# A change to a kernel

A Trainium2 kernel in raw Bass. Each change is traced through the code before it is run; then its result is given, and at the end why.

## The inputs

From the reference program:

~~~python
kernel_name = 'mk_flamingo_gated_d1_seqx_r8_0cec83'
~~~

The reference program's inputs, by name, type and shape:

~~~text
x: float32 [16, 128, 128]
ctx_1024: float32 [16, 128, 128]
fside_BxS2_0: float32 [16, 128]
g_xattn: float32 [1]
g_ffn: float32 [1]
L0_xattn_Wq: float32 [128, 128]
L0_xattn_bq: float32 [128]
L0_xattn_Wk: float32 [128, 128]
L0_xattn_bk: float32 [128]
L0_xattn_Wv: float32 [128, 128]
L0_xattn_bv: float32 [128]
L0_xattn_Wo: float32 [128, 128]
L0_xattn_bo: float32 [128]
L0_xattn_alpha_pos: float32 [16]
L0_xattn_alpha_neg: float32 [16]
L0_xattn_gamma: float32 []
L0_xattn_delta: float32 []
L0_ffn_Wqkv: float32 [6, 128, 3072]
L0_ffn_q_scale: float32 [6, 64]
L0_ffn_k_scale: float32 [6, 64]
L0_ffn_Wo: float32 [6, 1024, 128]
L0_ffn_ln_g: float32 [6, 128]
L0_ffn_ln_b: float32 [6, 128]
L0_ffn_W1: float32 [6, 128, 682]
L0_ffn_b1: float32 [6, 682]
L0_ffn_W2: float32 [6, 341, 128]
L0_ffn_b2: float32 [6, 128]
~~~

## The kernel

This version passes the check below. Parts that the changes do not touch are left out, as marked.

~~~python
from contextlib import ExitStack
import concourse.bass as bass
import numpy as np
from concourse import mybir
f32 = mybir.dt.float32
f32r = mybir.dt.float32r
ALU = mybir.AluOpType
ACT = mybir.ActivationFunctionType
AX = mybir.AxisListType.X
NB, NT, D = 16, 128, 128
H, DH = 16, 64
HALF = DH // 2
LAYERS = 6
# ... lines 14 to 18 left out
XH, XD = 16, 8
GH = 4
NG = H // GH
FG = 4
NF = NB // FG
# ... lines 24 to 27 left out
QK_AT = [0, 1, 3, 5]
V_AT = [2, 4]
def build(nc, t):
    ctx = ExitStack()
    with ctx:
        ctx.enter_context(nc.allow_non_contiguous_dma(reason="small vectors laid along the partitions"))
        def sb(name, shape, dt=f32):
            return ctx.enter_context(nc.sbuf_tensor(name, shape, dt))
# ... lines 36 to 40 left out
        ident = sb("ident", [128, 128])
# ... lines 42 to 46 left out
        eps = sb("eps", [128, 1])
# ... lines 48 to 61 left out
        square = sb("square", [128, 2, 512])
        by_cos = sb("by_cos", [128, 2, 512])
        by_sin = sb("by_sin", [128, 2, 512])
# ... lines 65 to 70 left out
        v = [sb(f"v{i}", [128, H, DH + 1]) for i in range(2)]
        s_sb = sb("s_sb", [128, 2, GH, NT])
        row_max = sb("row_max", [128, 2, GH])
        p_sb = sb("p_sb", [128, 2, GH, NT])
        p_T = sb("p_T", [128, 2, GH, NT])
# ... lines 76 to 82 stand in the diff
        xb_col = sb("xb_col", [128, 2])
        xb_row = sb("xb_row", [128, 2, D])
# ... lines 85 to 94 left out
        x_in = sb("x_in", [128, 2, D])
        c_in = sb("c_in", [128, 2, D])
# ... lines 97 to 101 left out
        d_pos = sb("d_pos", [128, 2, NT])
        d_neg = sb("d_neg", [128, 2, NT])
# ... lines 104 to 113 stand in the diff
        f_lo = sb("f_lo", [128, 2, 512], f32r)
        gelu = sb("gelu", [128, 2, 512])
        frac_k = xn
# ... lines 117 to 119 left out
        proj_ps = [bank("proj_ps0"), bank("proj_ps1")]
        tr_ps = bank("tr_ps")
        pt_ps = bank("pt_ps")
# ... lines 123 to 128 stand in the diff
        ld_wo = sem("ld_wo")
        ld_w2 = sem("ld_w2")
# ... lines 131 to 133 left out
        w_split = sem("w_split")
# ... lines 135 to 137 left out
        param_ready = sem("param_ready")
# ... lines 139 to 141 left out
        tr_evac = sem("tr_evac")
# ... lines 143 to 145 left out
        squared = sem("squared")
        rotated = sem("rotated")
# ... lines 148 to 153 left out
        v_ready = sem("v_ready")
        s_full = sem("s_full")
        masked = sem("masked")
# ... lines 157 to 160 left out
        pt_evac = sem("pt_evac")
        pv_full = sem("pv_full")
        recip_done = sem("recip_done")
        att_ready = sem("att_ready")
# ... lines 165 to 169 left out
        xs_ready = sem("xs_ready")
        stat_done = sem("stat_done")
        var_ready = sem("var_ready")
        log_done = sem("log_done")
        rstd_ready = sem("rstd_ready")
        xn_ready = sem("xn_ready")
# ... lines 176 to 180 left out
        gelu_done = sem("gelu_done")
        h_ready = sem("h_ready")
        fy_full = sem("fy_full")
        z_ready = sem("z_ready")
# ... lines 185 to 220 left out
        def tile_of(ap, n, lo=0, hi=D):
            return ap[:, bass.ds(n, 1), lo:hi].rearrange("p a b -> p (a b)")
        def flat(ap):
            return ap.rearrange("p a b -> p (a b)")
        def layer_slots(eng_fori, L, slot):
            T0 = L * NB
            slot(T0, 0, 0, first=True, behind=0)
            slot(T0 + 1, 1, 1, behind=1)
            with eng_fori(0, (NB - 4) // 2) as pair:
                n = pair * 2 + 2
                slot(T0 + n, n, 0)
                slot(T0 + n + 1, n + 1, 1)
            slot(T0 + NB - 2, NB - 2, 0, last_front=True)
            slot(T0 + NB - 1, NB - 1, 1, front_on=False)
        @block.sync
        def _(sp):
# ... lines 237 to 303 left out
            sp.wait_ge(ld_w, 16 * (LAYERS + 1))
            sp.wait_ge(ld_w1, 16 * (LAYERS + 1))
            sp.wait_ge(ld_wo, 16 * (LAYERS + 1))
            sp.wait_ge(ld_w2, 48 + 64 * LAYERS)
# ... lines 308 to 310 left out
        def _(pe):
# ... lines 312 to 317 left out
            pe.sem_inc(ft_full, NF)
            pe.sem_inc(gate_full, 3 * NF)
            pe.sem_inc(a_full, 3 * NF)
            pe.sem_inc(fy_full, NF)
            pe.wait_ge(const_ld, N_CONST)
            pe.wait_ge(setup_done, 2)
            def x_transpose(T, behind=2):
# ... lines 325 to 339 stand in the diff
                    pe.wait_ge(v_ready, T * 2 + 1)
# ... lines 341 to 347 stand in the diff
            def qk_transpose(T, c, after_x=False):
                pe.wait_ge(qk_ready, T * 4 + (c + 1))
                pe.wait_ge(tr_evac, T * 4 + c)
                if after_x:
                    pe.wait_ge(zt_evac, T + 2)
                for j in range(4):
                    mm = pe.transpose(tr_ps[:, 128 * j:128 * j + 128], qk[:, c, 128 * j:128 * j + 128], ident[:])
                mm.then_inc(tr_full, 1)
            def scores(T, par, g):
                pe.wait_ge(tr_evac, T * 4 + (2 * (g // 2) + 2))
                pe.wait_ge(masked, T * 4 + g)
                for j in range(GH):
                    pair, row = 2 * g + j // 2, 64 * (j % 2)
                    mm = pe.matmul(s_ps[:, j % 2, NT * (j // 2):NT * (j // 2 + 1)], q_T[par][row:row + 64, pair, :],
                                   k_T[par][row:row + 64, pair, :], start=True, stop=True)
                mm.then_inc(s_full, 1)
            def p_transpose(T, g, first=False):
                pe.wait_ge(p_ready, T * 4 + (g + 1))
                if not first:
                    pe.wait_ge(pt_evac, T * 4 + g)
                for j in range(GH):
                    mm = pe.transpose(pt_ps[:, 128 * j:128 * j + 128], p_sb[:, g % 2, j, :], ident[:])
                mm.then_inc(pt_full, 1)
            def values(T, par, g):
                pe.wait_ge(pt_evac, T * 4 + (g + 1))
                pe.wait_ge(v_ready, T * 2 + 2)
                pe.wait_ge(att_ready, T * 4 + g)
                for j in range(GH):
                    mm = pe.matmul(pv_ps[:, (DH + 1) * j:(DH + 1) * (j + 1)], p_T[:, g % 2, j, :],
                                   v[par][:, GH * g + j, :], start=True, stop=True)
                mm.then_inc(pv_full, 1)
            def att_transpose(T, i):
                pe.wait_ge(att_ready, T * 4 + (2 * i + 2))
                pe.wait_ge(ot_evac, T * 2 + i)
                if i == 0:
                    pe.wait_ge(xs_ready, T * 2)
                for j in range(4):
                    mm = pe.transpose(y_ps[:, 128 * j:128 * j + 128],
                                      att[:, 8 * i + 2 * j:8 * i + 2 * j + 2, :].rearrange("p a b -> p (a b)"), ident[:])
                mm.then_inc(ot_full, 1)
            def out_project(T, L):
                pe.wait_ge(ld_wo, L * 16)
                pe.wait_ge(ot_evac, T * 2 + 2)
                for c in range(8):
                    mm = pe.matmul(y_ps[:, 0:D], att_T[:, c, :], wo[:, c, :], start=(c == 0), stop=(c == 7))
                mm.then_inc(y_full, 1)
            def shift_state(T, src):
                pe.wait_ge(z_attn, T + 1)
                pe.matmul(y_ps[:, 0:D // 2], shift[:], src, start=True, stop=True).then_inc(sh_full, 1)
            def x_setup():
                pe.wait_ge(xw_ld, 64)
                for i in range(4):
                    mm = pe.transpose(pt_ps[:, 128 * i:128 * i + 128], xw_raw[:, i], ident[:])
# ... lines 401 to 422 left out
            def x_values(T, par, g, first=False):
# ... lines 424 to 427 left out
                for j in range(GH):
                    mm = pe.matmul(pv_ps[:, (XD + 1) * j:(XD + 1) * (j + 1)], p_T[:, g % 2, j, :],
                                   xv[:, par, GH * g + j, :], start=True, stop=True)
                mm.then_inc(pv_full, 1)
            def x_out(T):
                pe.wait_ge(att_ready, T * 4 + 4)
                pe.transpose(y_ps[:, 0:128], x_att[:].rearrange("p h d -> p (h d)"), ident[:]).then_inc(xo_full, 1)
# ... lines 435 to 437 left out
            def x_slot(T, par, first=False, front_on=True):
# ... lines 439 to 454 left out
                p_transpose(T, 2)
# ... lines 456 to 464 left out
            with pe.Fori(0, NB // 2 - 1) as pair:
# ... lines 466 to 468 left out
            p_transpose(NB - 1, 3)
            x_values(NB - 1, 1, 2)
# ... lines 471 to 539 stand in the diff
                    if c == 0:
                        pe.wait_ge(f_split, F + 1)
                    pe.wait_ge(w1_split, L)
                    for half, ps, full, free in ((1, proj_ps[0], gate_full, gelu_done), (0, proj_ps[1], a_full, h_ready)):
                        col = slice(half * FI + 128 * c, half * FI + 128 * c + FC[c])
                        pe.wait_ge(free, F * 3 + c)
                        o = ps[0:FC[c], :]
# ... lines 547 to 549 left out
                def f_down(j):
                    F = L * NF + j
                    pe.wait_ge(ld_w2, L * 64 - 16)
                    pe.wait_ge(h_ready, F * 3 + 3)
                    pe.wait_ge(z_ready, F + 12)
                    for i in range(FG):
                        for c in range(3):
                            k = FC[c] + (c == 2)
# ... lines 558 to 596 stand in the diff
            act.sem_inc(zt_evac, NB)
            act.sem_inc(squared, 4 * NB)
            act.sem_inc(inv_log, 4 * NB)
            act.sem_inc(inv_ready, 4 * NB)
            act.sem_inc(v_ready, 2 * NB)
            act.sem_inc(ot_evac, 2 * NB)
            act.sem_inc(log_done, NB)
            act.sem_inc(rstd_ready, NB)
            act.sem_inc(ft_evac, NF)
            act.sem_inc(gelu_done, 3 * NF)
            act.preload_act_table_set("natural_log_exp_and_others")
            act.wait_ge(setup_done, 2)
            act.wait_ge(const_ld, N_CONST)
            def x_out(T):
                act.wait_ge(zt_full, T + 1)
                half = D // 2
                for dst in (x_all, x_hi):
# ... lines 614 to 623 stand in the diff
                act.wait_ge(inv_log, T * 4 + (c + 1))
                act.activation(inv_norm[:, c, :], log_sq[:, c, :], ACT.Exp, scale=-0.5).then_inc(inv_ready, 1)
            def qk_out(T, par, c):
                act.wait_ge(tr_full, T * 4 + (c + 1))
# ... lines 628 to 636 stand in the diff
                if not first:
                    act.wait_ge(pt_full, T * 4 + (g - 1))
                act.activation(flat(p_sb[:, g % 2]), flat(s_sb[:, g % 2]), ACT.Exp).then_inc(p_ready, 1)
            def p_out(T, g):
                act.wait_ge(pt_full, T * 4 + (g + 1))
                act.activation(flat(p_T[:, g % 2]), pt_ps[:], ACT.Copy).then_inc(pt_evac, 1)
# ... lines 643 to 653 stand in the diff
            act.wait_ge(xw_full, 1)
            act.activation(flat(xw_T[:]), pt_ps[:], ACT.Copy).then_inc(xw_evac, 1)
            act.wait_ge(xvar_ready, 1)
            act.activation(x_log[:], x_mv[:, :, 1], ACT.Ln, bias=eps[:]).then_inc(xlog_done, 1)
            act.wait_ge(xlog_done, 1)
            act.activation(x_rstd[:], x_log[:], ACT.Exp, scale=-0.5).then_inc(xrstd_ready, 1)
            act.wait_ge(scalar_ready, 1)
            def x_inputs_out(T):
                act.wait_ge(xt_full, T + 1)
                act.activation(flat(xc_T[:]), tr_ps[:, 0:256], ACT.Copy).then_inc(xt_evac, 1)
            def x_qk_out(T, par):
# ... lines 665 to 667 left out
                act.activation(xq[:, par], proj_ps[0][:, 0:128], ACT.Identity, bias=q_scale[:, 1:2], scale=q_scale[:, 0:1])
                act.activation(xk[:], proj_ps[0][:, 128:256], ACT.Identity, bias=xb_col[:, 1:2]).then_inc(xqk_out, 1)
            def x_att_out(T):
                act.wait_ge(xo_full, T + 1)
                act.activation(x_att_T[:], y_ps[:, 0:128], ACT.Copy).then_inc(xo_evac, 1)
            def x_slot(T, par, first=False, front_on=True):
# ... lines 674 to 683 left out
                exps(T, 2)
                p_out(T, 2)
                if front_on:
                    x_qk_out(T + 1, 1 - par)
                exps(T, 3)
# ... lines 689 to 691 left out
            with act.Fori(0, NB // 2 - 1) as pair:
# ... lines 693 to 695 left out
            p_out(NB - 1, 3)
            x_att_out(NB - 1)
            act.wait_ge(xvar_ready, 2)
# ... lines 699 to 767 stand in the diff
                    F = L * NF + j
                    act.wait_ge(gate_full, F * 3 + (c + 1))
                    if j or c == 2:
                        act.wait_ge(h_ready, F * 3 + (c - 1))
# ... lines 772 to 804 stand in the diff
            dve.sem_inc(summed, 4 * NB)
            dve.sem_inc(norm_ready, 4 * NB)
            dve.sem_inc(z_attn, NB)
            dve.sem_inc(xs_ready, 2 * NB)
            dve.sem_inc(stat_done, NB)
            dve.sem_inc(var_ready, NB)
            dve.sem_inc(xn_ready, NB)
            dve.sem_inc(h_ready, 3 * NF)
            dve.sem_inc(z_staged, NB)
            dve.memset(eps[:], LN_EPS)
            for i in range(2):
                dve.memset(v[i][:, :, DH], 1.0)
# ... lines 817 to 820 left out
            for i in range(4):
                last = dve.tensor_tensor(tab[:, i], qk_scale[:, i // 2],
                                         rot[:, i, :].unsqueeze(1).to_broadcast([128, LAYERS, DH]), ALU.mult)
            last.then_inc(setup_done, 1)
            dve.wait_ge(setup_done, 2)
            def w_round(k, L1):
                col = slice(INNER * k, INNER * (k + 1))
                dve.tensor_copy(w_hi[:, col], w_raw[:, col]).then_inc(w_hi_done, 1)
# ... lines 829 to 844 stand in the diff
            def clamp_norm(T, c):
# ... lines 846 to 857 left out
            def sums_inverse(T, g):
                dve.wait_ge(pv_full, T * 4 + (g + 1))
                o = pv_ps[:, 0:GH * (DH + 1)].rearrange("p (h d) -> p h d", d=DH + 1)
                dve.reciprocal(inv_sum[:], o[:, :, DH]).then_inc(recip_done, 1)
# ... lines 862 to 867 left out
            def x_moments(src, time):
                for b in range(NB):
                    last = dve.bn_stats(x_st[:, b], src[:, b])
                last.then_inc(xstat_done, 1)
                dve.wait_ge(xstat_done, time)
                for b in range(NB):
                    last = dve.bn_aggr(x_mv[:, b], x_st[:, b])
# ... lines 875 to 977 left out
            for b in range(NB):
                dve.tensor_scalar(z[:, b], x_res[:, b], x_mv[:, b, 0:1], x_rstd[:, b:b + 1],
                                  ALU.subtract, ALU.mult).then_inc(z_ready, 1)
            def stage(T, n, groups_done):
# ... lines 982 to 1015 stand in the diff
                    mask(T, g)
                    row_maxima(T, g)
                    if front_on:
                        times_cos(T + 1, g, L - 1)
                        times_sin(T + 1, g, L - 1)
# ... lines 1021 to 1025 left out
                    if stats_ready is not None:
                        dve.wait_ge(stat_done, stats_ready)
                    if norm_on:
                        normalise(Tn, gn)
                def slot(T, n, par, first=False, behind=2, front_on=True, last_front=False):
                    if behind >= 2:
# ... lines 1032 to 1054 stand in the diff
                        dve.tensor_scalar(param[:], params[:, bass.ds(L - 1, 1), :].rearrange("p a b -> p (a b)"), 1.0, None,
                                          ALU.mult).then_inc(param_ready, 1)
                layer_slots(dve.Fori, L, slot)
                def f_gate(j, c):
                    F = L * NF + j
                    dve.wait_ge(gelu_done, F * 3 + (c + 1))
                    dve.wait_ge(a_full, F * 3 + (c + 1))
                    m = FC[c]
                    dve.scalar_tensor_tensor(h_T[j % 2][c][0:m, :], proj_ps[1][0:m, :], param[0:m, 2 + c:3 + c],
                                             gelu[0:m, (3 * j + c) % 2, :], ALU.add, ALU.mult).then_inc(h_ready, 1)
                def f_add(j):
                    F = L * NF + j
                    dve.wait_ge(fy_full, F + 1)
                    zg = flat(z[:, FG * j:FG * j + FG, :])
                    dve.tensor_tensor(zg, zg, s_ps[:, 0], ALU.add).then_inc(z_ready, 1)
                T, n = L * NB + NB, NB
# ... lines 1071 to 1108 stand in the diff
        def _(pool):
            pool.sem_inc(qk_added, 4 * NB)
            pool.sem_inc(qk_ready, 4 * NB)
            pool.sem_inc(x_split, NB)
            pool.sem_inc(f_split, NF)
            pool.memset(params[:], 0.0).then_inc(params_clear, 1)
            def w_rest(k, done):
                pool.wait_ge(w_hi_done, done)
                col = slice(INNER * k, INNER * (k + 1))
                pool.tensor_tensor(w_lo[:, col], w_raw[:, col], w_hi[:, col].bitcast(f32), ALU.subtract).then_inc(w_split, 1)
            for k in range(3):
                w_rest(k, k + 1)
            def split_x(T):
                pool.wait_ge(zt_evac, T + 1)
                pool.tensor_tensor(x_lo[:], x_all[:], x_hi[:].bitcast(f32), ALU.subtract).then_inc(x_split, 1)
            def add_rotated(T, c):
                pool.wait_ge(rotated, T * 4 + (c + 1))
                pool.wait_ge(tr_full, T * 4 + (c - 3))
                pool.tensor_tensor(heads(qk[:, c, :]), heads(by_cos[:, c % 2, :]),
                                   heads(by_sin[:, c % 2, :])[:, :, ::-1, :], ALU.add).then_inc(qk_added, 1)
# ... lines 1129 to 1142 left out
            def x_bias_pos(T, par, g, first=False):
# ... lines 1144 to 1146 left out
                pool.tensor_tensor(bias_pos[:, g % 2], d_pos[:, par].unsqueeze(1).to_broadcast([128, GH, NT]),
                                   alpha[:, 0, GH * g:GH * g + GH].unsqueeze(2).to_broadcast([128, GH, NT]),
                                   ALU.mult).then_inc(bias_ready, 1)
# ... lines 1150 to 1164 left out
            x_slot(0, 0, first=True)
            with pool.Fori(0, NB // 2 - 1) as pair:
# ... lines 1167 to 1180 stand in the diff
                        if g == 0:
                            scale_rotated(T, 3)
# ... lines 1183 to 1196 stand in the diff
                layer_slots(pool.Fori, L, slot)
                for j in range(NF):
                    F = L * NF + j
# ... lines 1200 to 1206 stand in the diff
    inv_freq = (one(1.0) / one(10000.0) ** (half / one(DH))).astype(np.float32)
    pos = np.arange(NT, dtype=np.float32)
    freqs = pos[:, None] * inv_freq[None, :]
    base = (half + one(0.4 * DH)) / one(1.4 * DH)
    power = (pos - NT // 2) / one(WINDOW // 2)
    scale = base[None, :] ** power[:, None]
    cos, sin = np.cos(freqs), np.sin(freqs)
    rot = np.zeros((NT, 4, DH), np.float32)
    for i, s in ((0, QK_SCALE * scale), (2, 1.0 / scale)):
# ... lines 1216 to 1243 left out
~~~

## The check

Each version is built for the chip and then run in the instruction-level simulator with its race detector on. The run must end, and the outputs must be finite and agree with the reference within bounds. A version can fail by a data race, a semaphore race, a deadlock, NaN or inf, wrong values, a read of memory that it has not written, or a refusal by the build. The simulator fills memory that was never written with NaN and refuses most reads of bytes that still belong to an earlier tile.

## Change 1, to the kernel above

~~~diff
--- before.py
+++ after.py
@@ -76,7 +76,7 @@
         inv_sum = sb("inv_sum", [128, GH])
         att = sb("att", [128, H, DH])
         att_T = sb("att_T", [128, INNER // 128, NT])
-        xs = sb("xs", [128, D])
+        xs = sb("xs", [128, 2, D])
         x_res = sb("x_res", [128, NB, D])
         xw_raw = sb("xw_raw", [128, 4, D])
         xw_T = sb("xw_T", [128, 4, D])
@@ -104,10 +104,10 @@
         bias_neg = sb("bias_neg", [128, GH, NT])
         x_att = sb("x_att", [128, XH, XD])
         x_att_T = sb("x_att_T", [128, NT])
-        stats = sb("stats", [128, 6])
-        mean_var = sb("mean_var", [128, 2])
-        log_var = sb("log_var", [128, 1])
-        rstd = sb("rstd", [128, 1])
+        stats = sb("stats", [128, 2, 6])
+        mean_var = sb("mean_var", [128, 2, 2])
+        log_var = sb("log_var", [128, 2])
+        rstd = sb("rstd", [128, 2])
         xn = sb("xn", [128, NB, D])
         f_all = sb("f_all", [128, 2, 512])
         f_hi = sb("f_hi", [128, 2, 512], f32r)
@@ -123,6 +123,7 @@
         s_ps = ctx.enter_context(nc.psum_tensor("s_ps", [128, 2, 512], f32))
         pv_ps = bank("pv_ps")
         y_ps = bank("y_ps")
+        first_ps = [pv_ps, y_ps]
         const_ld = sem("const_ld")
         ld_w = sem("ld_w")
         ld_w1 = sem("ld_w1")
@@ -325,15 +326,10 @@
                 pe.wait_ge(z_staged, T + 1)
                 pe.wait_ge(tr_evac, T * 4 - behind)
                 pe.transpose(tr_ps[:, 0:128], z_stage[:], ident[:]).then_inc(zt_full, 1)
-            def project(T, m, boundary=None):
+            def project(T, m, layer_first=False):
                 if m == 0:
                     pe.wait_ge(x_split, T + 1)
-                    if boundary is None:
-                        pe.wait_ge(v_ready, T * 2)
-                    else:
-                        pe.wait_ge(gelu_done, boundary * 12)
-                        pe.wait_ge(h_ready, boundary * 12)
-                        pe.wait_ge(w_split, boundary * 3)
+                    pe.wait_ge(v_ready, T * 2)
                 elif m == 1:
                     pe.wait_ge(rotated, T * 4)
                 elif m == 4:
@@ -341,7 +337,7 @@
                 else:
                     pe.wait_ge(rotated, T * 4 + (1, 2, None, 3)[m - 2])
                 col = slice(CHUNK_COL[m], CHUNK_COL[m] + 512)
-                ps = proj_ps[m % 2]
+                ps = (first_ps if layer_first else proj_ps)[m % 2]
                 pe.matmul(ps[:], x_hi[:], w_hi[:, col], start=True, stop=False)
                 pe.matmul(ps[:], x_hi[:], w_lo[:, col], start=False, stop=False)
                 pe.matmul(ps[:], x_lo[:], w_hi[:, col], start=False, stop=True).then_inc(proj_full, 1)
@@ -471,69 +467,30 @@
             x_values(NB - 1, 1, 3)
             x_out(NB - 1)
             x_out_project(NB - 1)
-            def front_rest(T):
-                for m in (2, 3, 4):
-                    project(T, m)
+            def first_chunk(T, L, m):
+                if m == 0:
+                    pe.wait_ge(w_split, L * 3)
+                    pe.wait_ge(att_ready, T * 4)
+                    pe.wait_ge(xs_ready, T * 2)
+                project(T, m, layer_first=True)
+            def first_transposes(T):
                 qk_transpose(T, 0)
-                project(T, 5)
                 qk_transpose(T, 1)
                 x_transpose(T + 1)
                 qk_transpose(T, 2, after_x=True)
             x_transpose(NB, behind=0)
-            project(NB, 0, boundary=1)
-            project(NB, 1)
-            front_rest(NB)
+            for m in range(6):
+                first_chunk(NB, 1, m)
+            first_transposes(NB)
             with pe.Fori(1, LAYERS + 1) as L:
-                def slot(T, n, par, first=False, behind=2, front_on=True, last_front=False):
-                    scores(T, par, 0)
-                    if front_on:
-                        project(T + 1, 0)
-                    if behind >= 1:
-                        p_transpose(T - 1, 3)
-                        values(T - 1, 1 - par, 2)
-                    if behind >= 2:
-                        shift_state(T - 2, tile_of(z, n - 2, D // 2))
-                    qk_transpose(T, 3)
-                    scores(T, par, 1)
-                    if front_on:
-                        project(T + 1, 1)
-                    p_transpose(T, 0)
-                    if behind >= 1:
-                        values(T - 1, 1 - par, 3)
-                        att_transpose(T - 1, 0)
-                    if front_on:
-                        project(T + 1, 2)
-                        qk_transpose(T + 1, 0)
-                    scores(T, par, 2)
-                    if front_on:
-                        project(T + 1, 3)
-                    p_transpose(T, 1)
-                    values(T, par, 0)
-                    if behind >= 1:
-                        att_transpose(T - 1, 1)
-                    if front_on:
-                        project(T + 1, 4)
-                        qk_transpose(T + 1, 1)
-                    scores(T, par, 3)
-                    if front_on:
-                        project(T + 1, 5)
-                        if not last_front:
-                            x_transpose(T + 2)
-                    p_transpose(T, 2)
-                    values(T, par, 1)
-                    if behind >= 1:
-                        out_project(T - 1, L)
-                    if front_on:
-                        qk_transpose(T + 1, 2, after_x=not last_front)
-                layer_slots(pe.Fori, L, slot)
-                def f_transpose(j):
+                def f_transpose(j, ps=pt_ps):
                     F = L * NF + j
                     pe.wait_ge(xn_ready, L * NB + (FG * j + FG))
                     pe.wait_ge(ft_evac, F)
                     if j == 0:
-                        pe.wait_ge(pt_evac, (L * NB + NB) * 4)
+                        pe.wait_ge(tr_evac, (L * NB + NB) * 4)
                     for i in range(FG):
-                        mm = pe.transpose(pt_ps[:, 128 * i:128 * i + 128], xn[:, FG * j + i, :], ident[:])
+                        mm = pe.transpose(ps[:, 128 * i:128 * i + 128], xn[:, FG * j + i, :], ident[:])
                     mm.then_inc(ft_full, 1)
                 def f_up(j, c):
                     F = L * NF + j
@@ -558,39 +515,88 @@
                             mm = pe.matmul(s_ps[:, 0, 128 * i:128 * i + 128], h_T[j % 2][c][0:k, 128 * i:128 * i + 128],
                                            w2[0:k, c, :], start=(c == 0), stop=(c == 2))
                     mm.then_inc(fy_full, 1)
+                def slot(T, n, par, first=False, behind=2, front_on=True, last_front=False):
+                    if first:
+                        pe.wait_ge(z_ready, L * NF + (NB - NF))
+                    scores(T, par, 0)
+                    if front_on:
+                        project(T + 1, 0)
+                    if behind >= 1:
+                        p_transpose(T - 1, 3)
+                        values(T - 1, 1 - par, 2)
+                    if behind >= 2:
+                        shift_state(T - 2, tile_of(z, n - 2, D // 2))
+                    qk_transpose(T, 3)
+                    scores(T, par, 1)
+                    if front_on:
+                        project(T + 1, 1)
+                    p_transpose(T, 0)
+                    if behind >= 1:
+                        values(T - 1, 1 - par, 3)
+                        att_transpose(T - 1, 0)
+                    if front_on:
+                        project(T + 1, 2)
+                        qk_transpose(T + 1, 0)
+                    scores(T, par, 2)
+                    if front_on:
+                        project(T + 1, 3)
+                    p_transpose(T, 1)
+                    values(T, par, 0)
+                    if behind >= 1:
+                        att_transpose(T - 1, 1)
+                    if front_on:
+                        project(T + 1, 4)
+                        qk_transpose(T + 1, 1)
+                    scores(T, par, 3)
+                    if front_on:
+                        project(T + 1, 5)
+                        if not last_front:
+                            x_transpose(T + 2)
+                    p_transpose(T, 2)
+                    values(T, par, 1)
+                    if behind >= 1:
+                        out_project(T - 1, L)
+                    if front_on:
+                        qk_transpose(T + 1, 2, after_x=not last_front)
+                    else:
+                        f_transpose(0, tr_ps)
+                layer_slots(pe.Fori, L, slot)
                 T, n = L * NB + NB, NB
                 p_transpose(T - 1, 3)
                 values(T - 1, 1, 2)
+                f_up(0, 0)
                 shift_state(T - 2, tile_of(z, n - 2, D // 2))
-                f_transpose(0)
                 values(T - 1, 1, 3)
-                f_up(0, 0)
                 f_transpose(1)
+                f_up(0, 1)
                 att_transpose(T - 1, 0)
-                f_up(0, 1)
+                f_up(0, 2)
                 att_transpose(T - 1, 1)
-                f_up(0, 2)
+                f_up(1, 0)
                 out_project(T - 1, L)
-                f_up(1, 0)
-                shift_state(T - 1, tile_of(z, n - 1, D // 2))
                 f_down(0)
                 f_up(1, 1)
+                shift_state(T - 1, tile_of(z, n - 1, D // 2))
                 f_transpose(2)
                 f_up(1, 2)
+                x_transpose(T, behind=0)
                 f_up(2, 0)
                 f_down(1)
                 f_transpose(3)
                 f_up(2, 1)
+                first_chunk(T, L + 1, 0)
                 f_up(2, 2)
-                x_transpose(T, behind=0)
+                first_chunk(T, L + 1, 1)
                 f_up(3, 0)
                 f_down(2)
+                first_chunk(T, L + 1, 2)
                 f_up(3, 1)
+                first_chunk(T, L + 1, 3)
                 f_up(3, 2)
-                project(T, 0, boundary=L + 1)
-                project(T, 1)
+                first_chunk(T, L + 1, 4)
+                first_chunk(T, L + 1, 5)
                 f_down(3)
-                front_rest(T)
+                first_transposes(T)
         @block.scalar
         def _(act):
             act.sem_inc(tr_evac, 4 * NB)
@@ -614,10 +620,10 @@
                     act.activation(dst[0:half, :], tr_ps[0:half, 0:NT], ACT.Copy)
                     last = act.activation(dst[half:D, 1:NT], tr_ps[half:D, 0:NT - 1], ACT.Copy)
                 last.then_inc(zt_evac, 1)
-            def square_chunk(T, c):
+            def square_chunk(T, c, ps=proj_ps):
                 act.wait_ge(proj_full, T * 6 + (QK_AT[c] + 1))
                 act.wait_ge(summed, T * 4 + (c - 1))
-                act.activation(square[:, c % 2, :], proj_ps[QK_AT[c] % 2][:], ACT.Square).then_inc(squared, 1)
+                act.activation(square[:, c % 2, :], ps[QK_AT[c] % 2][:], ACT.Square).then_inc(squared, 1)
             def norms(T, c):
                 act.wait_ge(norm_ready, T * 4 + (c + 1))
                 act.activation(log_sq[:, c, :], sumsq[:, c, :], ACT.Ln).then_inc(inv_log, 1)
@@ -628,9 +634,9 @@
                 dst = (q_T, k_T)[c % 2][par]
                 i = c // 2
                 act.activation(flat(dst[:, 4 * i:4 * i + 4, :]), tr_ps[:], ACT.Copy).then_inc(tr_evac, 1)
-            def v_out(T, par, i):
+            def v_out(T, par, i, ps=proj_ps):
                 act.wait_ge(proj_full, T * 6 + (V_AT[i] + 1))
-                act.activation(v[par][:, 8 * i:8 * i + 8, 0:DH], proj_ps[V_AT[i] % 2][:].rearrange("p (h d) -> p h d", d=DH),
+                act.activation(v[par][:, 8 * i:8 * i + 8, 0:DH], ps[V_AT[i] % 2][:].rearrange("p (h d) -> p h d", d=DH),
                                ACT.Copy).then_inc(v_ready, 1)
             def exps(T, g, first=False):
                 act.wait_ge(centered, T * 4 + (g + 1))
@@ -643,11 +649,11 @@
             def att_out(T, i):
                 act.wait_ge(ot_full, T * 2 + (i + 1))
                 act.activation(flat(att_T[:, 4 * i:4 * i + 4, :]), y_ps[:], ACT.Copy).then_inc(ot_evac, 1)
-            def ln_std(T):
+            def ln_std(T, par):
                 act.wait_ge(var_ready, T + 1)
-                act.activation(log_var[:], mean_var[:, 1:2], ACT.Ln, bias=eps[:]).then_inc(log_done, 1)
+                act.activation(log_var[:, par:par + 1], mean_var[:, par, 1:2], ACT.Ln, bias=eps[:]).then_inc(log_done, 1)
                 act.wait_ge(log_done, T + 1)
-                act.activation(rstd[:], log_var[:], ACT.Exp, scale=-0.5).then_inc(rstd_ready, 1)
+                act.activation(rstd[:, par:par + 1], log_var[:, par:par + 1], ACT.Exp, scale=-0.5).then_inc(rstd_ready, 1)
             act.wait_ge(bc_ld, N_BC)
             act.activation(tanh_g[:], gates[:, 2:4], ACT.Tanh).then_inc(tanh_done, 1)
             act.preload_act_table_set("natural_log_exp_and_others")
@@ -699,69 +705,29 @@
             act.activation(x_log[:], x_mv[:, :, 1], ACT.Ln, bias=eps[:]).then_inc(xlog_done, 1)
             act.wait_ge(xlog_done, 2)
             act.activation(x_rstd[:], x_log[:], ACT.Exp, scale=-0.5).then_inc(xrstd_ready, 1)
-            def front_rest(T):
-                square_chunk(T, 0)
-                square_chunk(T, 1)
-                act.preload_act_table_set("natural_log_exp_and_others")
-                norms(T, 0)
-                v_out(T, 0, 0)
-                square_chunk(T, 2)
-                norms(T, 1)
-                v_out(T, 0, 1)
+            def first_out(T):
+                for c in range(3):
+                    norms(T, c)
                 qk_out(T, 0, 0)
-                square_chunk(T, 3)
-                norms(T, 2)
                 qk_out(T, 0, 1)
                 x_out(T + 1)
                 qk_out(T, 0, 2)
             x_out(NB)
-            front_rest(NB)
+            square_chunk(NB, 0, first_ps)
+            square_chunk(NB, 1, first_ps)
+            v_out(NB, 0, 0, first_ps)
+            square_chunk(NB, 2, first_ps)
+            v_out(NB, 0, 1, first_ps)
+            square_chunk(NB, 3, first_ps)
+            first_out(NB)
             with act.Fori(1, LAYERS + 1) as L:
-                def slot(T, n, par, first=False, behind=2, front_on=True, last_front=False):
-                    norms(T, 3)
-                    if front_on:
-                        square_chunk(T + 1, 0)
-                    if behind >= 1:
-                        p_out(T - 1, 3)
-                    qk_out(T, par, 3)
-                    exps(T, 0)
-                    if front_on:
-                        norms(T + 1, 0)
-                        square_chunk(T + 1, 1)
-                    p_out(T, 0)
-                    if front_on:
-                        qk_out(T + 1, 1 - par, 0)
-                    exps(T, 1)
-                    if behind >= 1:
-                        att_out(T - 1, 0)
-                    if front_on:
-                        norms(T + 1, 1)
-                        v_out(T + 1, 1 - par, 0)
-                        square_chunk(T + 1, 2)
-                    p_out(T, 1)
-                    if behind >= 2:
-                        ln_std(T - 2)
-                    if front_on:
-                        qk_out(T + 1, 1 - par, 1)
-                    exps(T, 2)
-                    if behind >= 1:
-                        att_out(T - 1, 1)
-                    if front_on:
-                        norms(T + 1, 2)
-                        v_out(T + 1, 1 - par, 1)
-                        square_chunk(T + 1, 3)
-                        if not last_front:
-                            x_out(T + 2)
-                    p_out(T, 2)
-                    if front_on:
-                        qk_out(T + 1, 1 - par, 2)
-                    exps(T, 3)
-                layer_slots(act.Fori, L, slot)
-                def f_out(j):
+                def f_out(j, ps=pt_ps):
                     F = L * NF + j
                     act.wait_ge(ft_full, F + 1)
+                    if j == 0:
+                        act.wait_ge(param_ready, L)
                     for dst in (f_all, f_hi):
-                        last = act.activation(dst[:, j % 2, :], pt_ps[:], ACT.Identity,
+                        last = act.activation(dst[:, j % 2, :], ps[:], ACT.Identity,
                                               bias=param[:, 1:2], scale=param[:, 0:1])
                     last.then_inc(ft_evac, 1)
                 def f_gelu(j, c):
@@ -772,33 +738,81 @@
                     m = FC[c]
                     act.activation(gelu[0:m, (3 * j + c) % 2, :], proj_ps[0][0:m, :], ACT.Gelu,
                                    bias=param[0:m, 5 + c:6 + c]).then_inc(gelu_done, 1)
+                def slot(T, n, par, first=False, behind=2, front_on=True, last_front=False):
+                    norms(T, 3)
+                    if front_on:
+                        square_chunk(T + 1, 0)
+                    if behind >= 1:
+                        p_out(T - 1, 3)
+                    qk_out(T, par, 3)
+                    exps(T, 0)
+                    if front_on:
+                        norms(T + 1, 0)
+                        square_chunk(T + 1, 1)
+                    p_out(T, 0)
+                    if front_on:
+                        qk_out(T + 1, 1 - par, 0)
+                    exps(T, 1)
+                    if behind >= 1:
+                        att_out(T - 1, 0)
+                    if front_on:
+                        norms(T + 1, 1)
+                        v_out(T + 1, 1 - par, 0)
+                        square_chunk(T + 1, 2)
+                    p_out(T, 1)
+                    if behind >= 2:
+                        ln_std(T - 2, par)
+                    if front_on:
+                        qk_out(T + 1, 1 - par, 1)
+                    exps(T, 2)
+                    if behind >= 1:
+                        att_out(T - 1, 1)
+                    if front_on:
+                        norms(T + 1, 2)
+                        v_out(T + 1, 1 - par, 1)
+                        square_chunk(T + 1, 3)
+                        if not last_front:
+                            x_out(T + 2)
+                    p_out(T, 2)
+                    if front_on:
+                        qk_out(T + 1, 1 - par, 2)
+                    exps(T, 3)
+                    if not front_on:
+                        f_out(0, tr_ps)
+                layer_slots(act.Fori, L, slot)
                 T = L * NB + NB
                 p_out(T - 1, 3)
-                act.wait_ge(param_ready, L)
-                f_out(0)
-                ln_std(T - 2)
                 act.preload_act_table_set("gelu_and_others")
                 f_gelu(0, 0)
                 f_out(1)
+                f_gelu(0, 1)
                 att_out(T - 1, 0)
-                f_gelu(0, 1)
+                f_gelu(0, 2)
                 att_out(T - 1, 1)
-                f_gelu(0, 2)
                 f_gelu(1, 0)
                 f_gelu(1, 1)
                 f_out(2)
                 f_gelu(1, 2)
                 act.preload_act_table_set("natural_log_exp_and_others")
-                ln_std(T - 1)
+                ln_std(T - 2, 0)
+                ln_std(T - 1, 1)
                 act.preload_act_table_set("gelu_and_others")
+                x_out(T)
                 f_gelu(2, 0)
                 f_out(3)
                 f_gelu(2, 1)
+                square_chunk(T, 0, first_ps)
                 f_gelu(2, 2)
-                x_out(T)
-                for c in range(3):
-                    f_gelu(3, c)
-                front_rest(T)
+                square_chunk(T, 1, first_ps)
+                f_gelu(3, 0)
+                v_out(T, 0, 0, first_ps)
+                f_gelu(3, 1)
+                square_chunk(T, 2, first_ps)
+                f_gelu(3, 2)
+                act.preload_act_table_set("natural_log_exp_and_others")
+                v_out(T, 0, 1, first_ps)
+                square_chunk(T, 3, first_ps)
+                first_out(T)
         @block.vector
         def _(dve):
             dve.sem_inc(rotated, 4 * NB)
@@ -829,16 +843,16 @@
             dve.wait_ge(ld_w, 16)
             for k in range(3):
                 w_round(k, 0)
-            def by_table(T, c, layer, i, dst):
-                ps = proj_ps[QK_AT[c] % 2][:].rearrange("p (h d) -> p h d", d=DH)
+            def by_table(T, c, layer, i, dst, banks):
+                ps = banks[QK_AT[c] % 2][:].rearrange("p (h d) -> p h d", d=DH)
                 tb = tab[:, 2 * (c % 2) + i, bass.ds(layer, 1), :].to_broadcast([128, 8, DH])
                 return dve.tensor_tensor(dst[:, c % 2, :].rearrange("p (h d) -> p h d", d=DH), ps, tb, ALU.mult)
-            def times_cos(T, c, layer):
+            def times_cos(T, c, layer, banks=proj_ps):
                 dve.wait_ge(squared, T * 4 + (c + 1))
                 dve.wait_ge(qk_added, T * 4 + (c - 1))
-                by_table(T, c, layer, 0, by_cos)
-            def times_sin(T, c, layer):
-                by_table(T, c, layer, 1, by_sin).then_inc(rotated, 1)
+                by_table(T, c, layer, 0, by_cos, banks)
+            def times_sin(T, c, layer, banks=proj_ps):
+                by_table(T, c, layer, 1, by_sin, banks).then_inc(rotated, 1)
             def sum_squares(T, c):
                 dve.tensor_reduce(sumsq[:, c, :], square[:, c % 2, :].rearrange("p (h d) -> p h d", d=DH),
                                   AX, ALU.add).then_inc(summed, 1)
@@ -982,34 +996,33 @@
                 dve.wait_ge(z_ready, groups_done)
                 dve.wait_ge(zt_full, T)
                 dve.tensor_scalar(z_stage[:], tile_of(z, n), 1.0, None, ALU.mult).then_inc(z_staged, 1)
-            def chunk(T, c, layer):
-                times_cos(T, c, layer)
-                times_sin(T, c, layer)
+            def first_chunk(T, c, layer):
+                times_cos(T, c, layer, first_ps)
+                times_sin(T, c, layer, first_ps)
                 sum_squares(T, c)
                 clamp_norm(T, c)
             stage(NB, 0, NB)
             for c in range(4):
-                chunk(NB, c, 0)
-                if c == 2:
-                    stage(NB + 1, 1, NB)
+                first_chunk(NB, c, 0)
+            stage(NB + 1, 1, NB)
             with dve.Fori(1, LAYERS + 1) as L:
                 def add_out(T, n):
                     dve.wait_ge(y_full, T + 1)
                     zt = tile_of(z, n)
                     dve.tensor_tensor(zt, zt, y_ps[:, 0:D], ALU.add).then_inc(z_attn, 1)
-                def ln_stats(T, n):
+                def ln_stats(T, n, par):
                     zt = tile_of(z, n, 0, D // 2)
                     dve.wait_ge(sh_full, T + 1)
-                    dve.tensor_scalar(xs[:, 0:D // 2], zt, 1.0, None, ALU.mult).then_inc(xs_ready, 1)
-                    dve.tensor_copy(xs[:, D // 2:D], y_ps[:, 0:D // 2]).then_inc(xs_ready, 1)
+                    dve.tensor_scalar(xs[:, par, 0:D // 2], zt, 1.0, None, ALU.mult).then_inc(xs_ready, 1)
+                    dve.tensor_copy(xs[:, par, D // 2:D], y_ps[:, 0:D // 2]).then_inc(xs_ready, 1)
                     dve.wait_ge(xs_ready, T * 2 + 2)
-                    dve.bn_stats(stats[:], xs[:]).then_inc(stat_done, 1)
-                def ln_variance(T):
-                    dve.bn_aggr(mean_var[:], stats[:]).then_inc(var_ready, 1)
-                def ln_apply(T, n):
+                    dve.bn_stats(stats[:, par], xs[:, par]).then_inc(stat_done, 1)
+                def ln_variance(T, par):
+                    dve.bn_aggr(mean_var[:, par], stats[:, par]).then_inc(var_ready, 1)
+                def ln_apply(T, n, par):
                     dve.wait_ge(rstd_ready, T + 1)
-                    dve.tensor_scalar(tile_of(xn, n), xs[:],
-                                      mean_var[:, 0:1], rstd[:], ALU.subtract, ALU.mult).then_inc(xn_ready, 1)
+                    dve.tensor_scalar(tile_of(xn, n), xs[:, par],
+                                      mean_var[:, par, 0:1], rstd[:, par:par + 1], ALU.subtract, ALU.mult).then_inc(xn_ready, 1)
                 def step(T, g, behind=2, front_on=True, stats_ready=None):
                     Tn, gn = (T, g - 2) if g >= 2 else (T - 1, g + 2)
                     norm_on = g >= 2 or behind >= 1
@@ -1032,23 +1045,23 @@
                         add_out(T - 2, n - 2)
                     step(T, 0, behind, front_on)
                     if behind >= 2:
-                        ln_stats(T - 2, n - 2)
+                        ln_stats(T - 2, n - 2, par)
+                    if not front_on:
+                        dve.wait_ge(ld_w, L * 16 + 16)
+                        w_round(0, L + 1)
                     step(T, 1, behind, front_on, stats_ready=T - 1 if behind >= 2 else None)
                     if behind >= 2:
-                        ln_variance(T - 2)
+                        ln_variance(T - 2, par)
                     if front_on and not last_front:
                         stage(T + 2, n + 2, L * 4 + 12)
                     if not front_on:
-                        dve.wait_ge(ld_w, L * 16 + 16)
-                        w_round(0, L + 1)
+                        w_round(1, L + 1)
                     step(T, 2, behind, front_on)
                     if not front_on:
-                        w_round(1, L + 1)
+                        w_round(2, L + 1)
                     step(T, 3, behind, front_on)
-                    if not front_on:
-                        w_round(2, L + 1)
                     if behind >= 2:
-                        ln_apply(T - 2, n - 2)
+                        ln_apply(T - 2, n - 2, par)
                     if first:
                         dve.wait_ge(ld_w1, L * 16)
                         dve.tensor_copy(w1_hi[:], w1_raw[:]).then_inc(w1_hi_done, 1)
@@ -1071,38 +1084,38 @@
                 add_out(T - 2, n - 2)
                 sums_inverse(T - 1, 2)
                 normalise(T - 1, 2)
-                ln_stats(T - 2, n - 2)
+                ln_stats(T - 2, n - 2, 0)
                 sums_inverse(T - 1, 3)
                 dve.wait_ge(stat_done, T - 1)
                 normalise(T - 1, 3)
-                ln_variance(T - 2)
-                ln_apply(T - 2, n - 2)
+                ln_variance(T - 2, 0)
                 for c in range(3):
                     f_gate(0, c)
+                f_gate(1, 0)
                 add_out(T - 1, n - 1)
-                f_gate(1, 0)
-                ln_stats(T - 1, n - 1)
                 f_add(0)
+                stage(T, 0, L * NF + (NB - NF + 1))
+                ln_stats(T - 1, n - 1, 1)
                 dve.wait_ge(stat_done, T)
                 f_gate(1, 1)
-                ln_variance(T - 1)
-                stage(T, 0, L * NF + (NB - NF + 1))
+                ln_variance(T - 1, 1)
                 f_gate(1, 2)
-                ln_apply(T - 1, n - 1)
+                ln_apply(T - 2, n - 2, 0)
+                ln_apply(T - 1, n - 1, 1)
                 f_gate(2, 0)
                 f_add(1)
                 f_gate(2, 1)
+                first_chunk(T, 0, L % LAYERS)
                 f_gate(2, 2)
+                first_chunk(T, 1, L % LAYERS)
                 f_gate(3, 0)
                 f_add(2)
                 f_gate(3, 1)
+                first_chunk(T, 2, L % LAYERS)
                 f_gate(3, 2)
-                for c in range(4):
-                    chunk(T, c, L % LAYERS)
-                    if c == 1:
-                        f_add(3)
-                    if c == 2:
-                        stage(T + 1, 1, L * NF + (NB - NF + 1))
+                stage(T + 1, 1, L * NF + (NB - NF + 1))
+                first_chunk(T, 3, L % LAYERS)
+                f_add(3)
             dve.wait_ge(z_ready, NB + NF * LAYERS)
             dve.scalar_tensor_tensor(flat(z[:]), flat(z[:]), tanh_g[:, 1:2], flat(x_res[:]), ALU.mult, ALU.add).then_inc(result_ready, 1)
         @block.gpsimd
@@ -1167,14 +1180,15 @@
                 x_slot(pair * 2 + 1, 1)
                 x_slot(pair * 2 + 2, 0)
             x_slot(NB - 1, 1, front_on=False)
-            def front(T):
-                split_x(T)
+            def first_chunks(T):
                 add_rotated(T, 0)
                 for c in range(3):
                     add_rotated(T, c + 1)
+                for c in range(3):
                     scale_rotated(T, c)
                 split_x(T + 1)
-            front(NB)
+            split_x(NB)
+            first_chunks(NB)
             with pool.Fori(1, LAYERS + 1) as L:
                 def slot(T, n, par, first=False, behind=2, front_on=True, last_front=False):
                     for g in range(NG):
@@ -1183,14 +1197,12 @@
                         elif front_on:
                             scale_rotated(T + 1, g - 1)
                         center(T, g)
-                        if not front_on and g >= 2:
-                            w_rest(g - 2, L * 3 + (g - 1))
+                        if not front_on and 1 <= g < 3:
+                            w_rest(g - 1, L * 3 + g)
                         if front_on:
                             if g == 3 and not last_front:
                                 split_x(T + 2)
                             add_rotated(T + 1, g)
-                    if not front_on:
-                        w_rest(2, L * 3 + 3)
                     if first:
                         pool.wait_ge(w1_hi_done, L)
                         pool.tensor_tensor(w1_lo[:], w1_raw[:], w1_hi[:].bitcast(f32), ALU.subtract).then_inc(w1_split, 1)
@@ -1200,7 +1212,11 @@
                     pool.wait_ge(ft_evac, F + 1)
                     pool.tensor_tensor(f_lo[:, j % 2, :], f_all[:, j % 2, :], f_hi[:, j % 2, :].bitcast(f32),
                                        ALU.subtract).then_inc(f_split, 1)
-                front(L * NB + NB)
+                    if j == 0:
+                        w_rest(2, L * 3 + 3)
+                    if j == 2:
+                        split_x(L * NB + NB)
+                first_chunks(L * NB + NB)
 def constants():
     one = np.float32
     half = np.arange(0, DH, 2, dtype=np.float32)
~~~

### Trace

1. The hunks in diff order.
 - `xs`, `stats`, `mean_var`, `log_var` and `rstd` gain a two-slot axis.
 - `first_ps = [pv_ps, y_ps]` is new.
 - `project` loses the boundary waits and may write `first_ps`.
 - PE: `first_chunk`/`first_transposes` replace `front_rest`; `f_transpose(0, tr_ps)` moves to the end of the last slot; the tail interleaves next-layer chunks; the first slot waits on `z_ready`.
 - ACT: bank arguments, `ln_std(T, par)`, `f_out(0, tr_ps)` inside the last slot, new tail, moved table preloads.
 - DVE: bank arguments, slotted norm helpers, earlier `w_round`, new tail.
 - Pool: `w_rest` one group earlier, `w_rest(2)` after `f_split` 0, `split_x` after `f_split` 2, `first_chunks` adds all before scaling.

2. Slots and shapes. In a slot, `T - 2` has parity `par`; tail tiles 14 and 15 use 0 and 1. `stats[:, par]` is [128, 6], `mean_var[:, par, 1:2]` and `rstd[:, par:par + 1]` are [128, 1]. Every writer and reader of a tile uses the same parity. Tile 14 is applied late, after tile 15's statistics, but those go to slot 1. `ln_apply` waits `rstd_ready` T+1, which follows `var_ready`. Growth is about 0.5 KiB per partition.

3. Is `tr_ps` free for `f_transpose(0)`? It waits `tr_evac, (L * NB + NB) * 4`: for L=1 that is 128, the fourth `qk_out` of tile 31. The last `x_out` in the bank preceded, through `zt_evac`, `x_split` and the projections. `xn_ready` 20 needs tiles 16 to 19 only, normalised long before. After it, `f_transpose(1)` waits `ft_evac` L·4+1, so `f_out(0)` has read `tr_ps` before `x_transpose(T)` writes it.

4. The old j=0 wait on `pt_evac` is gone. Could `f_transpose(1)` overwrite `pt_ps` before `p_out(T-1, 3)` reads it? `values(T - 1, 1, 3)` precedes it on PE and waits `pt_evac` (T-1)·4+4 = T·4. That line closes it. The moved `param_ready` wait also sits ahead of `f_out(0)`; DVE writes `param` in the first slot.

5. Are `pv_ps` and `y_ps` free at chunk 0? `att_ready, T * 4` covers every normalisation of older tiles; `xs_ready, T * 2` covers the `tensor_copy` out of `y_ps`, whose increment is the second one. At T=16 `xs_ready` is preset to 32, but `x_transpose(16)` waits for a `stage` after all `NB` final `z_ready` increments, behind the DVE reads of the cross-attention outputs.

6. Within the six chunks. Bank 0 carries m=0, 2, 4: m=2 waits `rotated` T·4+1, and rotation waits `squared`; m=4 waits `v_ready` T·2+1. Bank 1 carries m=1, 3, 5 with `rotated` T·4+2 and +3. So PE, ACT and DVE accesses to one bank alternate under semaphores. Afterwards `values(T, par, 0)` waits `v_ready` T·2+2, and `y_ps` is next written at `att_transpose` or later, after `qk_transpose(T, 3)` has waited for the last rotated chunk.

7. Does `project(T+1, 0)` collide with feed-forward reads of `proj_ps`, the gelu/h waits being removed? `f_down(3)` precedes it on PE and waits `h_ready` F·3+3; each `f_gate` first waits `gelu_done`. Both banks have been read.

8. `s_ps`: `f_down` and `scores` share it. Layer 1 begins with `z_ready` 16; the first-slot threshold is 4+12=16. Layer 2 needs 20, after four `f_add`. So `scores` follows `f_add(3)`. `f_down(j)` waits F+12, hence the preceding `f_add`.

9. Weights. `w_round(0)` now runs before step 1 of the last slot. DVE step 3 of the slot before waited `squared` for chunk 3, hence `proj_full` of m=5; the Trainium skill's TensorE page states that MATMULs complete in program order, so no projection still reads `w_hi` or `w_lo`. Pool g=1 waits `w_hi_done` L·3+1 and g=2 waits L·3+2, both issued earlier on DVE than the masks that those centers need. `w_rest(2)` follows `f_split` 0, and `first_chunk` waits `w_split` (L+1)·3. The SP load loop is left out; its semaphore totals are unchanged here.

10. Does the tail deadlock? `f_up(0, 0)` needs Pool's split 0, needing `f_out(0)`, which needs only the already issued transpose. `values(..., 3)` waits for normalise 2, which needs only values 2. `f_up(0, 1)` needs `f_gate(0, 0)`, behind `ln_stats(T - 2)`; `shift_state(T - 2)` and values 3 are already issued. `out_project` and `f_down(0)` precede `f_up(1, 1)`, which needs `f_gate(1, 0)`, placed before `add_out(T - 1)`. Then `shift_state(T - 1)` feeds `ln_stats(T - 1)`, and `f_up(1, 2)` needs `f_gate(1, 1)` after it. No cycle.

11. Middle of the tail. ACT `ln_std(T - 1, 1)` needs `var_ready`, which DVE raises before `f_gate(1, 2)`: present. `x_transpose(T)` has its stage; `x_out(T)` precedes `f_gelu(2, 0)`; Pool's `split_x` follows split 2. `f_transpose(3)` needs `xn_ready` L·16+16; both applies precede `f_gate(2, 0)`. `first_chunk(0)` then feeds square 0, placed after `f_gelu(2, 1)`; DVE rotates it between `f_gate(2, 1)` and `f_gate(2, 2)`.

12. End of the tail. `f_up(3, 0)` needs `f_gate(2, 2)`, behind chunk 0 only. Chunk 2 feeds `v_out` 0 between `f_gelu(3, 0)` and `(3, 1)`; chunk 3 feeds square 2 before `f_gelu(3, 2)`. DVE chunk 2 waits `qk_added` T·4+1 from Pool, which has only split 3 ahead of it, and `f_out(3)` is earlier on ACT. `add_rotated(T, 3)` needs `tr_full` T·4, already true; scaling then gets `norms` from `first_out`. `stage(T + 1)` precedes the wait in `x_transpose(T + 1)`.

13. Reused buffers. `f_hi` slot 0 is rewritten by `f_out(2)` after PE finished `f_up(0, 2)`; slot 1 by `f_out(3)` after `f_up(1, 2)`. `h_T[0]` is rewritten by `f_gate(2, 0)` after `f_down(0)`, and `h_T[1]` after `f_down(1)`. `x_out(T + 1)` rewrites `x_hi` only after all six chunks, by PE order.

14. Activation tables: Ln and Exp run under the natural-log set, including `ln_std` between two preloads; Gelu runs under its own. `square_chunk` under the gelu set occurred before too, ahead of the removed preload. The entry to each loop trip has the natural-log set.

15. Forecast: a pass. The riskiest new access is PE writing next-layer projections into `pv_ps` and `y_ps`; `pe.wait_ge(att_ready, T * 4)` and `pe.wait_ge(xs_ready, T * 2)` close its entry. The residual doubt is in left-out helpers such as `clamp_norm`, `scale_rotated` and the SP loop.

Verdict before the run: it passes the check (chance of passing: 83 in 100).

### Result

The version passed the check.

## Why change 1 passed

A near version failed with a data race:

~~~text
PsumBankConflict: PSUM bank conflict (core 0): PE WRITE(s_ps) and the earlier DVE READ(s_ps) both use PSUM bank 4, partitions 0-31, and nothing orders them: the earlier instruction is DVE instruction #1258 and engine PE is only synchronized with DVE instructions through #1255.
Prior Instruction I-4482 : DVE TensorTensor wait:S[fy_full]>=R[DVE_tmp_4479] out=[dt.float32@z_set+1536:[[2048, 128], [1, 512]]] in=[dt.float32@z_set+1536:[[2048, 128], [1, 512]], dt.float32@s_ps_set:[[1024, 128], [1, 512]]] op=AluOpType.add  update:S[z_ready]++1
[cut]
~~~

From that version to this one:

~~~diff
--- before.py
+++ after.py
@@ -517,4 +517,6 @@
                     mm.then_inc(fy_full, 1)
                 def slot(T, n, par, first=False, behind=2, front_on=True, last_front=False):
+                    if first:
+                        pe.wait_ge(z_ready, L * NF + (NB - NF))
                     scores(T, par, 0)
                     if front_on:
~~~

The easiest place to break is `s_ps` at the layer boundary. `f_add(3)` reads `s_ps[:, 0]`, and the next layer's `scores(T, par, 0)` writes both halves of `s_ps`.

In the passing kernel DVE ran `f_add(3)` between chunks 1 and 2. PE's `project(T, 5)` waits `rotated` T*4+3, the chunk 2 increment, so PE was already behind the read. Change 1 moves `f_add(3)` after `first_chunk(T, 3, L % LAYERS)`, the end of DVE's layer body. The other waits of PE up to the first `scores` reach at most chunk 3's rotation: Pool runs all four `add_rotated` before scaling, so `qk_ready` implies `rotated` T*4+4.

The added `pe.wait_ge(z_ready, L * NF + (NB - NF))` orders the pair: 16 at L=1, which the initial `NB` increments meet, and 20 at L=2, reached only after four `f_add`.

The near version lacks only that wait and its `if first:`. Its message names a DVE add waiting on `fy_full`, updating `z_ready`, at `z_set+1536`; 1536 = 12 × 128, so j=3. The PE writer is not named; likely `scores(T, par, 0)`. PE was synchronized through #1255, likely chunk 3's `times_sin`, and the read is #1258.

The deciding rule comes from the message, and the PSUM page agrees: two engines on one bank and quadrant need an ordering.

On a chip. No chip run of this version is shown, and a pass in the simulator leaves that open.

The trace in hindsight. The forecast was right. Step 8 decided it: thresholds 16 and 20 place `scores` after `f_add(3)`, which the near run confirms is needed. It did not say that moving `f_add(3)` removed the older protection, and step 15 ranked `pv_ps` and `y_ps` as riskier.

Step 10 is false in two places. `f_out(0)` "needs only the already issued transpose": it also waits `act.wait_ge(param_ready, L)`, as step 4 says. Normalise 2 "needs only values 2": on DVE it also stands behind `add_out(T - 2, n - 2)`, which waits `y_full`. Neither makes a cycle.

Steps 5 and 9 rest partly on left-out lines (the cross-attention reads and the SP loads). The pass settles the doubt of step 15 about left-out helpers for the simulator only.

To carry over. When a PSUM reader moves past the last instruction whose semaphore the next writer waits for, find a wait whose count includes that reader's own increment or that of a later compute instruction on its engine. Check this first at a loop's back edge, where the writer is in the next trip.
